# A change to a kernel

A Trainium2 kernel in Tile for eight cores. Each change is traced through the code before it is run; then its result is given, and at the end why.

## The inputs

From the reference program:

~~~python
kernel_name = 'mk_sandwich_d1_jaxref_r4_d56d23'
~~~

The reference program's inputs, by name, type and shape, before any split over the cores:

~~~text
L0_attn_x: bfloat16 [4, 1024, 512]
L0_attn_Wq: bfloat16 [512, 512]
L0_attn_Wk: bfloat16 [512, 128]
L0_attn_Wv: bfloat16 [512, 128]
L0_attn_Wo: bfloat16 [512, 512]
L0_ffn_gate_w: bfloat16 [64, 512]
L0_ffn_gate_up_proj: bfloat16 [64, 512, 384]
L0_ffn_down_proj: bfloat16 [64, 192, 512]
L0_ffn_shared_gate_w: bfloat16 [384, 512]
L0_ffn_shared_up_w: bfloat16 [384, 512]
L0_ffn_shared_down_w: bfloat16 [512, 384]
~~~

## The kernel

This version passes the check below. Lines that stand in the diff are not repeated here, as marked.

~~~python
import numpy as np
import concourse.bass as bass
import concourse.tile as tile
from concourse import mybir
from concourse.kernels.custom_comms.mesh import tile_mesh_allgather_device, tile_mesh_alltoall_device
G = [list(range(8))]
W8 = ("core_a", "core_b", "hbm")
BF = mybir.dt.bfloat16
F32 = mybir.dt.float32
I32 = mybir.dt.int32
U32 = mybir.dt.uint32
ALU = mybir.AluOpType
ACTF = mybir.ActivationFunctionType
AX = mybir.AxisListType
NB, S, D, E, CAP, I_, SI = 4, 1024, 512, 64, 128, 192, 384
T = NB * S
EPS = 1e-5
def input_shard_spec():
    return {
        "L0_attn_x": (None, W8, None),
        "L0_attn_Wq": (None, W8),
        "L0_attn_Wk": (None, W8),
        "L0_attn_Wv": (None, W8),
        "L0_ffn_gate_up_proj": (W8, None, None),
        "L0_ffn_down_proj": (W8, None, None),
    }
def _tables():
    import ml_dtypes
    bf = ml_dtypes.bfloat16
    inv = 1.0 / 10000.0 ** (np.arange(8, dtype=np.float32) / 8)
    fr = np.outer(np.arange(S, dtype=np.float32), inv)
    c, s = np.cos(fr), np.sin(fr)
    rope = np.zeros((128, S), np.float32)
    for h in range(4):
        for d in range(16):
            rope[32 * h + d] = c[:, d // 2]
            rope[32 * h + 16 + d] = (-1.0 if d % 2 == 0 else 1.0) * s[:, d // 2]
    ident = np.eye(128, dtype=np.float32)
    tri = (np.arange(128)[:, None] <= np.arange(128)[None, :]).astype(np.float32)
    rep = np.zeros((128, 128), np.float32)
    for r in range(32):
        for cc in range(128):
            rep[r, cc] = 1.0 if r % 16 == cc % 16 else 0.0
    selb = np.zeros((128, 8, 128), np.float32)
    for e in range(8):
        for a in range(16):
            for b in range(8):
                selb[e * 16 + a, b, 8 * a + b] = 1.0
    diag = np.zeros((128, 8, 8), np.float32)
    for e in range(8):
        diag[e * 16:(e + 1) * 16, e, :] = 1.0
    iota16 = np.tile(np.arange(16, dtype=np.float32)[None], (128, 1))
    big = np.concatenate([ident, tri, rep, selb.reshape(128, -1), diag.reshape(128, -1), iota16], 1).astype(bf)
    small = np.zeros((128, 40), np.float32)
    small[:, 0] = np.arange(128)
    small[:, 1] = T + 128 + np.arange(128)
    small[:, 8:40] = (np.arange(32) + 1)[None]
    return rope.astype(bf), big, small
def kernel(tc: tile.TileContext, ins: dict, outs: list) -> None:
    nc = tc.nc
    x, wq, wk, wv = (ins["L0_attn_" + k] for k in ("x", "Wq", "Wk", "Wv"))
    wo = ins["L0_attn_Wo"]
    gw, gup, dwn = ins["L0_ffn_gate_w"], ins["L0_ffn_gate_up_proj"], ins["L0_ffn_down_proj"]
    sg, su, sd = ins["L0_ffn_shared_gate_w"], ins["L0_ffn_shared_up_w"], ins["L0_ffn_shared_down_w"]
    out = outs[0][:, :, :].rearrange("b (r p) d -> b p r d", p=128)
    rope_np, big_np, small_np = _tables()
    rope_d = nc.inline_tensor(rope_np, name="rope_tab")
    big_d = nc.inline_tensor(big_np, name="big_tab")
    small_d = nc.inline_tensor(small_np, name="small_tab")
# ... lines 70 to 76 stand in the diff
        tc.tile_pool(name="dram", bufs=1, space=bass.MemoryType.DRAM) as dp,
    ):
# ... lines 79 to 128 stand in the diff
        nc.gpsimd.tensor_copy(wav[:, :, 0:16], wqv)
        nc.gpsimd.tensor_copy(wav[:, :, 16:32:2], wqv[:, :, 1:16:2])
        nc.gpsimd.tensor_copy(wav[:, :, 17:32:2], wqv[:, :, 0:16:2])
        nc.gpsimd.tensor_copy(wb[:, :, 0:16], wks[:])
# ... lines 133 to 151 stand in the diff
            nc.vector.bn_stats(st[:], src)
# ... lines 153 to 178 stand in the diff
                nc.tensor.transpose(ps[:, k, :], src[:, 128 * k:128 * k + 128], ident)
            o = wp.tile([128, 4, 128], BF, name=name)
# ... lines 181 to 261 stand in the diff
            mv, r = lnstats(ps[:], "lna")
# ... lines 263 to 276 stand in the diff
                nc.tensor.matmul(pg[:], xT[:, k, :], gwT[:, k, :], start=(k == 0), stop=(k == 3))
            lg = wp.tile([128, E + 2], F32, name="lg")
            nc.vector.memset(lg[:, E:E + 2], -3.0e38)
            nc.vector.tensor_copy(lg[:, 0:E], pg[:])
            m8 = wp.tile([128, 8], F32, name="m8")
            nc.vector.max(m8[:], lg[:, 0:E])
            nm = wp.tile([128, 1], F32, name="nm")
            nc.vector.tensor_scalar(nm[:], m8[:, 0:1], -1.0, None, ALU.mult)
            ex = wp.tile([128, E], F32, name="ex")
            es = wp.tile([128, 1], F32, name="es")
            nc.scalar.activation(ex[:], lg[:, 0:E], ACTF.Exp, bias=nm[:], accum_out=es[:])
            nc.vector.memset(m8[:, 6:8], -3.0e38)
            lr = wp.tile([128, E + 2], F32, name="lr")
            nc.vector.match_replace(lr[:], m8[:], lg[:], 3.0e38)
            mw = wp.tile([128, 8, 16], BF, name="mw")
            lrv = lr[:, 0:E].rearrange("p (r e) -> p r e", r=8)
            nc.vector.tensor_scalar(mw[:, :, 0:8], lrv, 1.0e38, None, ALU.is_ge)
            rs = wp.tile([128, 1], F32, name="rs")
            nc.vector.reciprocal(rs[:], es[:])
# ... lines 296 to 308 stand in the diff
            th = wp.tile([128, 3, 128], F32, name="th", bufs=1)
            nc.scalar.activation(th[:], pgt[:], ACTF.Tanh, scale=0.5)
            tg = wp.tile([128, 3, 128], F32, name="tg", bufs=1)
# ... lines 312 to 425 stand in the diff
~~~

## The check

Each version is built for the chip and then run in the instruction-level simulator with its race detector on. The run must end, and the outputs must be finite and agree with the reference within bounds. A version can fail by a data race, a semaphore race, a deadlock, NaN or inf, wrong values, a read of memory that it has not written, or a refusal by the build. The simulator fills memory that was never written with NaN and refuses most reads of bytes that still belong to an earlier tile. Tile gives a tile its slot at its first write; tiles of one tag take their slots in the order in which the code first writes them, while other ready work may be reordered; a deadlock over slots is found when the kernel is built.

## Change 1, to the kernel above

~~~diff
--- before.py
+++ after.py
@@ -70,7 +70,7 @@
     with (
         tc.sbuf_pool(name="const", bufs=1) as cp,
         tc.sbuf_pool(name="work", bufs=2) as wp,
-        tc.sbuf_pool(name="ptile", bufs=4) as pp,
+        tc.sbuf_pool(name="ptile", bufs=5) as pp,
         tc.psum_pool(name="psS", bufs=2) as psS,
         tc.psum_pool(name="psA", bufs=1) as psA,
         tc.psum_pool(name="psM", bufs=3) as psM,
@@ -79,50 +79,28 @@
         xs = cp.tile([128, NB, D], BF, name="xs")
         xv = x[:, :, :].rearrange("b p d -> p b d")
         nc.sync.dma_start(out=xs[:, 0, :], in_=xv[:, 0, :])
-        big = cp.tile([128, big_np.shape[1]], BF, name="big")
-        nc.scalar.dma_start(out=big[:], in_=big_d[:, :])
+        NCB = big_np.shape[1]
+        big = cp.tile([128, NCB], BF, name="big")
+        nc.scalar.dma_start(out=big[:, 0:384], in_=big_d[:, 0:384])
+        wqs = cp.tile([128, 4, 64], BF, name="wqs")
+        nc.scalar.dma_start(out=wqs[:], in_=wq[:, :].rearrange("(k p) c -> p k c", p=128))
+        for b in range(1, NB):
+            nc.sync.dma_start(out=xs[:, b, :], in_=xv[:, b, :])
         ident, tri, rep = big[:, 0:128], big[:, 128:256], big[0:32, 256:384]
         selb = big[:, 384:384 + 1024].rearrange("p (b s) -> p b s", b=8)
         diag = big[:, 1408:1408 + 64]
         iota16 = big[:, 1472:1488]
-        wqs = cp.tile([128, 4, 64], BF, name="wqs")
-        nc.sync.dma_start(out=wqs[:], in_=wq[:, :].rearrange("(k p) c -> p k c", p=128))
         wks = cp.tile([128, 4, 16], BF, name="wks")
-        nc.sync.dma_start(out=wks[:], in_=wk[:, :].rearrange("(k p) c -> p k c", p=128))
+        nc.scalar.dma_start(out=wks[:], in_=wk[:, :].rearrange("(k p) c -> p k c", p=128))
         wb = cp.tile([128, 4, 48], BF, name="wb")
-        nc.sync.dma_start(out=wb[:, :, 32:48], in_=wv[:, :].rearrange("(k p) c -> p k c", p=128))
+        nc.scalar.dma_start(out=wb[:, :, 32:48], in_=wv[:, :].rearrange("(k p) c -> p k c", p=128))
         rope = cp.tile([128, S], BF, name="rope")
         nc.scalar.dma_start(out=rope[:], in_=rope_d[:, :])
-        nc.sync.dma_start(out=xs[:, 1:4, :], in_=xv[:, 1:4, :])
-        small = cp.tile([128, 40], F32, name="small")
-        nc.scalar.dma_start(out=small[:], in_=small_d[:, :])
-        wos = cp.tile([128, 4, D], BF, name="wos")
-        nc.sync.dma_start(out=wos[:], in_=wo[:, :].rearrange("(k p) c -> p k c", p=128))
-        gws = cp.tile([64, D], BF, name="gws")
-        nc.sync.dma_start(out=gws[:], in_=gw[:, :])
-        sgs = cp.tile([128, 3, D], BF, name="sgs")
-        nc.sync.dma_start(out=sgs[:], in_=sg[:, :].rearrange("(c p) d -> p c d", p=128))
-        sus = cp.tile([128, 3, D], BF, name="sus")
-        nc.sync.dma_start(out=sus[:], in_=su[:, :].rearrange("(c p) d -> p c d", p=128))
-        sds = cp.tile([128, 4, SI], BF, name="sds")
-        nc.sync.dma_start(out=sds[:], in_=sd[:, :].rearrange("(c p) d -> p c d", p=128))
-        gus = cp.tile([128, 8, 4, SI], BF, name="gus")
-        dns = cp.tile([96, 8, 2, D], BF, name="dns")
-        for e in range(8):
-            nc.sync.dma_start(out=gus[:, e], in_=gup[e, :, :].rearrange("(k p) c -> p k c", p=128))
-            nc.sync.dma_start(out=dns[:, e], in_=dwn[e, :, :].rearrange("(k p) c -> p k c", p=96))
-        mhalf = cp.tile([128, 1], F32, name="mhalf")
+        ropk = cp.tile([48, S], BF, name="ropk")
+        nc.scalar.dma_start(out=ropk[0:32, :], in_=rope_d[0:32, :])
+        mhalf = cp.tile([128, 4], F32, name="mhalf")
         nc.gpsimd.memset(mhalf[:], -0.5)
-        ones = cp.tile([128, 128], BF, name="ones")
-        nc.gpsimd.memset(ones[:], 1.0)
-        zer = cp.tile([128, 4, D], BF, name="zer")
-        nc.gpsimd.memset(zer[:], 0.0)
-        vps = []
-        for b in range(NB):
-            vp = cp.tile([128, 8, 32], BF, name=f"vp{b}")
-            nc.gpsimd.memset(vp[:], 0.0)
-            nc.gpsimd.memset(vp[:, :, 16:17], 1.0)
-            vps.append(vp)
+        nc.vector.memset(ropk[32:48, :], 1.0)
         wa = cp.tile([128, 4, 4, 32], BF, name="wa")
         wqv = wqs[:].rearrange("p k (h d) -> p (k h) d", h=4)
         wav = wa[:].rearrange("p k h d -> p (k h) d")
@@ -133,19 +111,14 @@
         nc.gpsimd.tensor_copy(wb[:, :, 16:32:2], wks[:, :, 1:16:2])
         nc.gpsimd.tensor_copy(wb[:, :, 17:32:2], wks[:, :, 0:16:2])
         xtab = dp.tile([T + 128, D], BF, name="xtab")
-        ptab = dp.tile([T + 128, D], BF, name="ptab")
-        nc.scalar.dma_start(out=xtab[T:T + 128, :], in_=zer[:, 0, :])
-        for i in range(8):
-            nc.scalar.dma_start(
-                out=ptab[512 * i:512 * (i + 1), :].rearrange("(k p) d -> p k d", p=128), in_=zer[:])
-        nc.scalar.dma_start(out=ptab[T:T + 128, :], in_=zer[:, 0, :])
+        ptabs = [dp.tile([T + 128, D], BF, name="ptab0"), dp.tile([T + 128, D], BF, name="ptab1")]
         def misc(shape, dt):
             return psM.tile(shape, dt, name="m", tag="m")
-        def rstd(stats_mv, n, name):
+        def rstd(var, n, name):
             r = wp.tile([128, n], F32, name=name)
             ve = wp.tile([128, n], F32, name=name + "e")
-            nc.gpsimd.tensor_scalar(ve[:], stats_mv, EPS, None, ALU.add)
-            nc.gpsimd.tensor_tensor(r[:], ve[:], mhalf[:].to_broadcast([128, n]), ALU.pow)
+            nc.vector.tensor_scalar(ve[:], var, EPS, None, ALU.add)
+            nc.gpsimd.tensor_tensor(r[:], ve[:], mhalf[:, 0:n], ALU.pow)
             return r
         def lnstats(src, name):
             st = wp.tile([128, 6], F32, name=name + "s")
@@ -153,26 +126,6 @@
             mv = wp.tile([128, 2], F32, name=name + "mv")
             nc.vector.bn_aggr(mv[:], st[:])
             return mv, rstd(mv[:, 1:2], 1, name + "r")
-        sgT = cp.tile([128, 4, SI], BF, name="sgT")
-        suT = cp.tile([128, 4, SI], BF, name="suT")
-        sdT = cp.tile([128, 3, D], BF, name="sdT")
-        gwT = cp.tile([128, 4, E], BF, name="gwT")
-        def weights_T():
-            for src, dst in ((sgs, sgT), (sus, suT)):
-                for k in range(4):
-                    ps = misc([128, 3, 128], BF)
-                    for c in range(3):
-                        nc.tensor.transpose(ps[:, c, :], src[:, c, 128 * k:128 * k + 128], ident)
-                    nc.vector.tensor_copy(dst[:, k, :], ps[:].rearrange("p c t -> p (c t)"))
-            for k in range(3):
-                ps = misc([128, 4, 128], BF)
-                for c in range(4):
-                    nc.tensor.transpose(ps[:, c, :], sds[:, c, 128 * k:128 * k + 128], ident)
-                nc.vector.tensor_copy(sdT[:, k, :], ps[:].rearrange("p c t -> p (c t)"))
-            ps = misc([128, 4, 64], BF)
-            for k in range(4):
-                nc.tensor.transpose(ps[:, k, :], gws[:, 128 * k:128 * k + 128], ident[0:64, 0:64])
-            nc.vector.tensor_copy(gwT[:], ps[:])
         def transpose4(src, name):
             ps = misc([128, 4, 128], BF)
             for k in range(4):
@@ -181,81 +134,169 @@
             nc.vector.tensor_copy(o[:], ps[:])
             return o
         state = [dict() for _ in range(NB)]
-        def prologue(b):
-            st = state[b]
+        def ln_gather(b):
             mv, r = lnstats(xs[:, b, :], "ln1")
             xn = wp.tile([128, D], BF, name="xn")
             nc.vector.tensor_scalar(xn[:], xs[:, b, :], mv[:, 0:1], r[:], ALU.subtract, ALU.mult)
             xT = transpose4(xn, "xT")
-            xall = wp.tile([128, 8, 512], BF, name="xall", tag="b8", bufs=3)
+            xall = wp.tile([128, 8, 512], BF, name="xall", tag="b8", bufs=4)
             tile_mesh_allgather_device(tc, xall[:], xT[:].rearrange("p k t -> p (k t)"),
                                        "R p f -> S p R f", replica_groups=G)
-            xa = xall[:].rearrange("p r (k t) -> p k r t", k=4)
+            state[b]["xall"] = xall
+        for b in range(NB):
+            ln_gather(b)
+        def gate(dst, src):
+            nc.gpsimd.tensor_copy(dst, src)
+        xl = state[3]["xall"]
+        small = cp.tile([128, 40], F32, name="small")
+        nc.scalar.dma_start(out=small[:], in_=small_d[:, :])
+        wos = cp.tile([128, 4, D], BF, name="wos")
+        gws = cp.tile([64, D], BF, name="gws")
+        sgs = [pp.tile([128, D], BF, name=f"sg{c}", tag="xg", bufs=10) for c in range(3)]
+        sus = [pp.tile([128, D], BF, name=f"su{c}", tag="xg", bufs=10) for c in range(3)]
+        sds = [pp.tile([128, SI], BF, name=f"sd{c}", tag="xg", bufs=10) for c in range(4)]
+        gus = cp.tile([128, 8, 4, SI], BF, name="gus")
+        dns = cp.tile([96, 8, 2, D], BF, name="dns")
+        zer = cp.tile([128, 1, D], BF, name="zer")
+        gate(big[:, 384:386], xl[:, 7, 0:2])
+        nc.sync.dma_start(out=big[:, 384:NCB], in_=big_d[:, 384:NCB])
+        gate(gws[:, 0:2], xl[0:64, 7, 0:2])
+        nc.sync.dma_start(out=gws[:], in_=gw[:, :])
+        for c in range(3):
+            gate(sgs[c][:, 0:2], xl[:, 7, 0:2])
+            nc.sync.dma_start(out=sgs[c][:], in_=sg[128 * c:128 * c + 128, :])
+        for c in range(3):
+            gate(sus[c][:, 0:2], sgs[c][:, 0:2])
+            nc.sync.dma_start(out=sus[c][:], in_=su[128 * c:128 * c + 128, :])
+        for c in range(4):
+            gate(sds[c][:, 0:2], sus[c % 3][:, 0:2])
+            nc.sync.dma_start(out=sds[c][:], in_=sd[128 * c:128 * c + 128, :])
+        gate(wos[:, 0, 0:2], sds[0][:, 0:2])
+        nc.sync.dma_start(out=wos[:], in_=wo[:, :].rearrange("(k p) c -> p k c", p=128))
+        ones = cp.tile([128, 128], BF, name="ones")
+        nc.gpsimd.memset(ones[:], 1.0)
+        vps = []
+        for b in range(NB):
+            vp = cp.tile([128, 8, 32], BF, name=f"vp{b}")
+            nc.gpsimd.memset(vp[:], 0.0)
+            nc.gpsimd.memset(vp[:, :, 16:17], 1.0)
+            vps.append(vp)
+        nc.gpsimd.memset(zer[:], 0.0)
+        def expert_loads():
+            prev = wos[:, 0, 0:2]
+            for e in range(8):
+                gate(gus[:, e, 0, 0:2], prev)
+                nc.sync.dma_start(out=gus[:, e], in_=gup[e, :, :].rearrange("(k p) c -> p k c", p=128))
+                gate(dns[:, e, 0, 0:2], gus[0:96, e, 0, 0:2])
+                nc.sync.dma_start(out=dns[:, e], in_=dwn[e, :, :].rearrange("(k p) c -> p k c", p=96))
+                prev = gus[:, e, 0, 0:2]
+            nc.gpsimd.tensor_scalar(zer[:, 0, 0:2], prev, 0.0, 0.0, ALU.min, ALU.max)
+            nc.sync.dma_start(out=xtab[T:T + 128, :], in_=zer[:, 0, :])
+            for r, (b0, nb) in enumerate(rounds):
+                for i in range(2 * b0, 2 * (b0 + nb)):
+                    nc.sync.dma_start(
+                        out=ptabs[r][512 * i:512 * (i + 1), :].rearrange("(k p) d -> p k d", p=128), in_=zer[:].to_broadcast([128, 4, D]))
+                nc.sync.dma_start(out=ptabs[r][T:T + 128, :], in_=zer[:, 0, :])
+        sgT = cp.tile([128, 4, SI], BF, name="sgT")
+        suT = cp.tile([128, 4, SI], BF, name="suT")
+        sdT = cp.tile([128, 3, D], BF, name="sdT")
+        gwT = cp.tile([128, 4, E], BF, name="gwT")
+        def weights_T():
+            ps = misc([128, 4, 64], BF)
+            for k in range(4):
+                nc.tensor.transpose(ps[:, k, :], gws[:, 128 * k:128 * k + 128], ident[0:64, 0:64])
+            nc.vector.tensor_copy(gwT[:], ps[:])
+            for src, dst in ((sgs, sgT), (sus, suT)):
+                for k in range(4):
+                    ps = misc([128, 3, 128], BF)
+                    for c in range(3):
+                        nc.tensor.transpose(ps[:, c, :], src[c][:, 128 * k:128 * k + 128], ident)
+                    nc.vector.tensor_copy(dst[:, k, :], ps[:].rearrange("p c t -> p (c t)"))
+            for k in range(3):
+                ps = misc([128, 4, 128], BF)
+                for c in range(4):
+                    nc.tensor.transpose(ps[:, c, :], sds[c][:, 128 * k:128 * k + 128], ident)
+                nc.vector.tensor_copy(sdT[:, k, :], ps[:].rearrange("p c t -> p (c t)"))
+        def qkv(b):
+            st = state[b]
+            xa = st["xall"][:].rearrange("p r (k t) -> p k r t", k=4)
             qp = wp.tile([128, S], BF, name="qp")
             kb = wp.tile([48, S], BF, name="kb")
             kp = wp.tile([128, S], BF, name="kp")
+            st["qp"], st["kp"] = qp, kp
             for n in range(2):
                 sl = slice(512 * n, 512 * n + 512)
+                pb = misc([48, 512], F32)
+                for k in range(4):
+                    nc.tensor.matmul(pb[:].rearrange("p (r t) -> p r t", r=4), wb[:, k, :],
+                                     xa[:, k, 4 * n:4 * n + 4, :], start=(k == 0), stop=(k == 3))
+                nc.vector.tensor_tensor(kb[:, sl], pb[:], ropk[:, sl], ALU.mult)
                 ps = misc([128, 512], F32)
                 for k in range(4):
                     nc.tensor.matmul(ps[:].rearrange("p (r t) -> p r t", r=4), wa[:, k].rearrange("p h d -> p (h d)"),
                                      xa[:, k, 4 * n:4 * n + 4, :], start=(k == 0), stop=(k == 3))
                 nc.vector.tensor_tensor(qp[:, sl], ps[:], rope[:, sl], ALU.mult)
-                ps = misc([48, 512], F32)
-                for k in range(4):
-                    nc.tensor.matmul(ps[:].rearrange("p (r t) -> p r t", r=4), wb[:, k, :],
-                                     xa[:, k, 4 * n:4 * n + 4, :], start=(k == 0), stop=(k == 3))
-                nc.vector.tensor_tensor(kb[0:32, sl], ps[0:32, :], rope[0:32, sl], ALU.mult)
-                nc.vector.tensor_copy(kb[32:48, sl], ps[32:48, :])
-                ps = misc([128, 512], F32)
-                nc.tensor.matmul(ps[:], rep, kb[0:32, sl], start=True, stop=True)
-                nc.vector.tensor_copy(kp[:, sl], ps[:])
-            ps = misc([128, 8, 16], F32)
-            for j in range(8):
-                nc.tensor.matmul(ps[:, j, :], kb[32:48, 128 * j:128 * j + 128], ident[32:48, 32:48],
-                                 start=True, stop=True)
-            nc.vector.tensor_copy(vps[b][:, :, 0:16], ps[:])
-            st["qp"], st["kp"] = qp, kp
-            st["on"] = wp.tile([128, 8, 4, 16], BF, name="on")
-        def attention(b, I):
+                pk = misc([128, 512], F32)
+                nc.tensor.matmul(pk[:], rep, kb[0:32, sl], start=True, stop=True)
+                nc.vector.tensor_copy(kp[:, sl], pk[:])
+                pv = misc([128, 4, 16], F32)
+                for j in range(4):
+                    jj = 4 * n + j
+                    nc.tensor.matmul(pv[:, j, :], kb[32:48, 128 * jj:128 * jj + 128], ident[32:48, 32:48],
+                                     start=True, stop=True)
+                nc.vector.tensor_copy(vps[b][:, 4 * n:4 * n + 4, 0:16], pv[:])
+        steps = []
+        for b in range(NB):
+            for J in range(4):
+                js = [2 * J, 2 * J + 1] + list(range(2 * J))
+                for n, j in enumerate(js):
+                    steps.append((b, J, j, n == 0, n == len(js) - 1))
+        accs = {}
+        def s_exp(b, J, j, first, last):
             st = state[b]
-            qp, kp, on = st["qp"], st["kp"], st["on"]
-            acc = psA.tile([128, 512], F32, name="acc")
-            nj = 4 * I + 4
-            for j in range(nj):
-                qo = 128 * max(0, j - 4 * I)
-                for hp in range(2):
-                    sp = psS.tile([128, 2, 512], F32, name="sp")
-                    for hh in range(2):
-                        h = 2 * hp + hh
-                        hs = slice(32 * h, 32 * h + 32)
-                        nc.tensor.matmul(sp[:, hh, qo:512], kp[hs, 128 * j:128 * j + 128],
-                                         qp[hs, 512 * I + qo:512 * I + 512], start=True, stop=True)
-                    pt = pp.tile([128, 2, 512], BF, name="pt")
-                    nc.scalar.activation(pt[:, :, qo:512], sp[:, :, qo:512], ACTF.Exp, scale=0.25)
-                    if j >= 4 * I:
-                        nc.gpsimd.tensor_tensor(pt[:, :, qo:qo + 128], pt[:, :, qo:qo + 128],
-                                                tri.unsqueeze(1).to_broadcast([128, 2, 128]), ALU.mult)
-                    for hh in range(2):
-                        h = 2 * hp + hh
-                        nc.tensor.matmul(acc[32 * h:32 * h + 32, qo:512], vps[b][:, j, :], pt[:, hh, qo:512],
-                                         start=(j == 0), stop=(j == nj - 1), skip_group_check=True)
-            asb = wp.tile([128, 512], BF, name="asb")
+            qp, kp = st["qp"], st["kp"]
+            qo = 128 if j == 2 * J + 1 else 0
+            sp = psS.tile([128, 4, 256], F32, name="sp", tag="sp")
+            for h in (0, 2, 1, 3):
+                hs = slice(32 * h, 32 * h + 32)
+                nc.tensor.matmul(sp[:, h, qo:256], kp[hs, 128 * j:128 * j + 128],
+                                 qp[hs, 256 * J + qo:256 * J + 256], start=True, stop=True)
+            pt = pp.tile([128, 4, 256], BF, name="pt")
+            nc.scalar.activation(pt[:, :, qo:256], sp[:, :, qo:256], ACTF.Exp, scale=0.25)
+            if j >= 2 * J:
+                nc.gpsimd.affine_select(pt[:, :, qo:qo + 128], pt[:, :, qo:qo + 128], [[0, 4], [1, 128]],
+                                        ALU.is_ge, 0.0, base=0, channel_multiplier=-1)
+            return pt, qo
+        def pv_step(b, J, j, first, last, pt, qo):
+            if first:
+                accs[(b, J)] = psA.tile([128, 256], F32, name="acc", tag="acc")
+            acc = accs[(b, J)]
+            for h in range(4):
+                nc.tensor.matmul(acc[32 * h:32 * h + 32, qo:256], vps[b][:, j, :], pt[:, h, qo:256],
+                                 start=first, stop=last, skip_group_check=True)
+            if not last:
+                return
+            if "on" not in state[b]:
+                state[b]["on"] = wp.tile([128, 8, 4, 16], BF, name="on")
+            on = state[b]["on"]
+            asb = wp.tile([128, 256], BF, name="asb")
             nc.vector.tensor_copy(asb[:], acc[:])
-            ps = misc([128, 4, 4, 32], F32)
-            for i in range(4):
+            ps = misc([128, 2, 4, 32], F32)
+            for i in range(2):
                 nc.tensor.matmul(ps[:, i].rearrange("p h d -> p (h d)"), asb[:, 128 * i:128 * i + 128], ident,
                                  start=True, stop=True)
-            rc = wp.tile([128, 4, 4, 1], F32, name="rc")
+            rc = wp.tile([128, 2, 4, 1], F32, name="rc")
             nc.vector.reciprocal(rc[:], ps[:, :, :, 16:17])
-            nc.vector.tensor_tensor(on[:, 4 * I:4 * I + 4], ps[:, :, :, 0:16],
-                                    rc[:].to_broadcast([128, 4, 4, 16]), ALU.mult)
+            nc.vector.tensor_tensor(on[:, 2 * J:2 * J + 2], ps[:, :, :, 0:16],
+                                    rc[:].to_broadcast([128, 2, 4, 16]), ALU.mult)
+            if J == 3:
+                of = wp.tile([128, 8, 64], BF, name="of")
+                tile_mesh_alltoall_device(tc, of[:], on[:].rearrange("p i h d -> p i (h d)"), replica_groups=G)
+                state[b]["of"] = of
         mws = cp.tile([128, NB, 8, 16], BF, name="mws")
         def post(b):
             st = state[b]
-            of = wp.tile([128, 8, 64], BF, name="of")
-            tile_mesh_alltoall_device(tc, of[:], st["on"][:].rearrange("p i h d -> p i (h d)"), replica_groups=G)
-            oT = transpose4(of[:].rearrange("p r f -> p (r f)"), "oT")
+            oT = transpose4(st["of"][:].rearrange("p r f -> p (r f)"), "oT")
             ps = misc([128, 512], F32)
             for k in range(4):
                 nc.tensor.matmul(ps[:], oT[:, k, :], wos[:, k, :], start=(k == 0), stop=(k == 3))
@@ -263,14 +304,14 @@
             z = cp.tile([128, D], F32, name=f"z{b}")
             nc.vector.scalar_tensor_tensor(z[:], ps[:], r[:], xs[:, b, :], ALU.mult, ALU.add)
             mr = cp.tile([128, 1], F32, name=f"mr{b}")
-            nc.vector.tensor_tensor(mr[:], mv[:, 0:1], r[:], ALU.mult)
+            nc.gpsimd.tensor_tensor(mr[:], mv[:, 0:1], r[:], ALU.mult)
             mv2, r2 = lnstats(z[:], "lnb")
             xn2 = wp.tile([128, D], BF, name="xn2")
             nc.vector.tensor_scalar(xn2[:], z[:], mv2[:, 0:1], r2[:], ALU.subtract, ALU.mult)
             st["z"], st["mr"] = z, mr
             tile_mesh_allgather_device(
                 tc, xtab[S * b:S * b + S, :].rearrange("(r p) f -> p r f", p=128), xn2[:],
-                "R p f -> S p R f", replica_groups=G)
+                "R p f -> S p R f", replica_groups=G, stream="x")
             xT = transpose4(xn2, "x2T")
             pg = misc([128, E], F32)
             for k in range(4):
@@ -296,13 +337,18 @@
             nc.vector.scalar_tensor_tensor(mw[:, :, 8:16], ex[:].rearrange("p (r e) -> p r e", r=8), rs[:],
                                            mw[:, :, 0:8], ALU.mult, ALU.mult)
             tile_mesh_alltoall_device(tc, mws[:, b], mw[:], replica_groups=G)
+            st["x2T"] = xT
+        def shared_up(b):
+            st = state[b]
+            xT = st["x2T"]
             hs = cp.tile([128, 3, 128], BF, name=f"hs{b}")
             pgt = misc([128, 3, 128], F32)
-            put = misc([128, 3, 128], F32)
             for c in range(3):
                 for k in range(4):
                     nc.tensor.matmul(pgt[:, c, :], sgT[:, k, 128 * c:128 * c + 128], xT[:, k, :],
                                      start=(k == 0), stop=(k == 3))
+            put = misc([128, 3, 128], F32)
+            for c in range(3):
                 for k in range(4):
                     nc.tensor.matmul(put[:, c, :], suT[:, k, 128 * c:128 * c + 128], xT[:, k, :],
                                      start=(k == 0), stop=(k == 3))
@@ -312,114 +358,167 @@
             nc.vector.scalar_tensor_tensor(tg[:], th[:], 1.0, pgt[:], ALU.add, ALU.mult)
             nc.vector.scalar_tensor_tensor(hs[:], tg[:], 0.5, put[:], ALU.mult, ALU.mult)
             st["hs"] = hs
-        def routing(b0, nb):
-            nt = 8 * nb
-            M = mws[:, b0:b0 + nb].rearrange("p b r c -> p (b r) c")
-            C = misc([128, nt, 8], F32)
+        rounds = [(0, 3), (3, 1)]
+        msum = [None]
+        def route_batch(b):
+            st = state[b]
+            M = mws[:, b]
+            C = misc([128, 8, 8], F32)
             nc.tensor.matmul(C[:], tri, M[:, :, 0:8], start=True, stop=False, skip_group_check=True)
-            for t in range(nt - 1):
-                n = nt - 1 - t
-                nc.tensor.matmul(C[:, t + 1:nt, :], ones[:], M[:, t:t + 1, 0:8].to_broadcast([128, n, 8]),
-                                 start=False, stop=(t == nt - 2), skip_group_check=True)
-            pos = wp.tile([128, nt, 8], I32, name="pos", bufs=1)
+            if b:
+                nc.tensor.matmul(C[:], ones[:], msum[0][:].unsqueeze(1).to_broadcast([128, 8, 8]),
+                                 start=False, stop=False, skip_group_check=True)
+            for t in range(7):
+                n = 7 - t
+                nc.tensor.matmul(C[:, t + 1:8, :], ones[:], M[:, t:t + 1, 0:8].to_broadcast([128, n, 8]),
+                                 start=False, stop=(t == 6), skip_group_check=True)
+            pos = wp.tile([128, 8, 8], I32, name="pos")
             nc.vector.tensor_tensor(pos[:], C[:], M[:, :, 0:8], ALU.mult)
             nc.vector.tensor_scalar(pos[:], pos[:], 1, None, ALU.subtract)
-            hi_i = wp.tile([128, nt, 8], I32, name="hii", bufs=1)
-            lo_i = wp.tile([128, nt, 8], I32, name="loi", bufs=1)
-            nc.vector.tensor_scalar(hi_i[:], pos[:], 3, None, ALU.arith_shift_right)
-            nc.vector.tensor_scalar(lo_i[:], pos[:], 7, None, ALU.bitwise_and)
-            hi = wp.tile([128, nt, 8], BF, name="hib", bufs=1)
-            lo = wp.tile([128, nt, 8], BF, name="lob", bufs=1)
-            nc.vector.tensor_scalar(hi[:], hi_i[:], 20, None, ALU.min)
-            nc.vector.tensor_copy(lo[:], lo_i[:])
-            HI = wp.tile([128, nt * 8, 16], BF, name="HI", bufs=1)
-            nc.vector.tensor_tensor(HI[:], hi[:].rearrange("p t e -> p (t e)").unsqueeze(2).to_broadcast([128, nt * 8, 16]),
-                                    iota16.unsqueeze(1).to_broadcast([128, nt * 8, 16]), ALU.is_equal)
-            LO = wp.tile([128, nt * 8, 8], BF, name="LO", bufs=1)
-            nc.vector.tensor_tensor(LO[:], lo[:].rearrange("p t e -> p (t e)").unsqueeze(2).to_broadcast([128, nt * 8, 8]),
-                                    iota16[:, 0:8].unsqueeze(1).to_broadcast([128, nt * 8, 8]), ALU.is_equal)
-            LV = wp.tile([128, nt, 3, 8, 8], BF, name="LV", bufs=1)
-            LOt = LO[:].rearrange("p (t e) b -> p t (e b)", t=nt)
+            hl_i = wp.tile([128, 2, 64], I32, name="hli")
+            pf = pos[:].rearrange("p t e -> p (t e)")
+            nc.vector.tensor_scalar(hl_i[:, 0], pf, 3, None, ALU.arith_shift_right)
+            nc.vector.tensor_scalar(hl_i[:, 1], pf, 7, None, ALU.bitwise_and)
+            hl = wp.tile([128, 2, 64], BF, name="hl")
+            nc.vector.tensor_copy(hl[:], hl_i[:])
+            HI = wp.tile([128, 64, 16], BF, name="HI", bufs=3)
+            nc.vector.tensor_tensor(HI[:], hl[:, 0].unsqueeze(2).to_broadcast([128, 64, 16]),
+                                    iota16.unsqueeze(1).to_broadcast([128, 64, 16]), ALU.is_equal)
+            LO = wp.tile([128, 64, 8], BF, name="LO")
+            nc.vector.tensor_tensor(LO[:], hl[:, 1].unsqueeze(2).to_broadcast([128, 64, 8]),
+                                    iota16[:, 0:8].unsqueeze(1).to_broadcast([128, 64, 8]), ALU.is_equal)
+            LV = wp.tile([128, 8, 3, 8, 8], BF, name="LV", bufs=3)
+            LOt = LO[:].rearrange("p (t e) b -> p t (e b)", t=8)
             nc.vector.tensor_tensor(LV[:, :, 0].rearrange("p t e b -> p t (e b)"), LOt,
-                                    small[:, 8 + 8 * b0:8 + 8 * b0 + nt].unsqueeze(2).to_broadcast([128, nt, 64]), ALU.mult)
+                                    small[:, 8 + 8 * b:16 + 8 * b].unsqueeze(2).to_broadcast([128, 8, 64]), ALU.mult)
             nc.vector.tensor_scalar(LV[:, :, 1].rearrange("p t e b -> p t (e b)"), LOt, small[:, 0:1], None, ALU.mult)
-            nc.vector.tensor_tensor(LV[:, :, 2], LO[:].rearrange("p (t e) b -> p t e b", t=nt),
-                                    M[:, :, 8:16].unsqueeze(3).to_broadcast([128, nt, 8, 8]), ALU.mult)
+            nc.vector.tensor_tensor(LV[:, :, 2], LO[:].rearrange("p (t e) b -> p t e b", t=8),
+                                    M[:, :, 8:16].unsqueeze(3).to_broadcast([128, 8, 8, 8]), ALU.mult)
+            st["HI"], st["LV"] = HI, LV
+            if b + 1 < NB:
+                with nc.allow_low_precision("counts up to 32 are exact in bf16"):
+                    ms = wp.tile([128, 8], BF, name="ms")
+                    nc.vector.tensor_reduce(ms[:], M[:, :, 0:8].rearrange("p t e -> p e t"), AX.X, ALU.add)
+                    if b:
+                        nc.vector.tensor_tensor(ms[:], ms[:], msum[0][:], ALU.add)
+                msum[0] = ms
+        def slots(b0, nb):
             Gp = misc([128, 3, 64], F32)
-            HIt = HI[:].rearrange("p (t e) a -> p t (e a)", t=nt)
-            for t in range(nt):
-                nc.tensor.matmul(Gp[:], HIt[:, t, :], LV[:, t].rearrange("p v e b -> p v (e b)"),
-                                 start=(t == 0), stop=(t == nt - 1))
-            gm = wp.tile([128, 3, 64], BF, name="gm", bufs=1)
+            n = 0
+            for b in range(b0, b0 + nb):
+                HIt = state[b]["HI"][:].rearrange("p (t e) a -> p t (e a)", t=8)
+                LV = state[b]["LV"]
+                for t in range(8):
+                    nc.tensor.matmul(Gp[:], HIt[:, t, :], LV[:, t].rearrange("p v e b -> p v (e b)"),
+                                     start=(n == 0), stop=(n == 8 * nb - 1))
+                    n += 1
+            gm = wp.tile([128, 3, 64], BF, name="gm")
             nc.vector.tensor_tensor(gm[:], Gp[:], diag.unsqueeze(1).to_broadcast([128, 3, 64]), ALU.mult)
             R = misc([128, 3, 8], F32)
             gmv = gm[:].rearrange("p v (e b) -> p b v e", b=8)
             for bb in range(8):
                 nc.tensor.matmul(R[:], selb[:, bb, :], gmv[:, bb], start=(bb == 0), stop=(bb == 7))
-            rs = wp.tile([128, 3, 8], F32, name="rsb", bufs=1)
+            rs = wp.tile([128, 3, 8], F32, name="rsb")
             nc.vector.tensor_copy(rs[:], R[:])
-            inv = wp.tile([128, 8], F32, name="inv", bufs=1)
+            inv = wp.tile([128, 8], F32, name="inv")
             nc.vector.tensor_scalar(inv[:], rs[:, 0], 0.5, small[:, 1:2], ALU.is_lt, ALU.mult)
-            ia = wp.tile([128, 8], F32, name="ia", bufs=1)
+            ia = wp.tile([128, 8], F32, name="ia")
             nc.vector.scalar_tensor_tensor(ia[:], rs[:, 0], 128.0, rs[:, 1], ALU.mult, ALU.add)
-            idx = wp.tile([128, 8], U32, name="idx", bufs=1)
+            idx = wp.tile([128, 8], U32, name="idx")
             nc.vector.scalar_tensor_tensor(idx[:], ia[:], -128.0, inv[:], ALU.add, ALU.add)
-            wsl = wp.tile([128, 8], F32, name="wsl", bufs=1)
+            wsl = wp.tile([128, 8], F32, name="wsl")
             nc.vector.tensor_scalar(wsl[:], rs[:, 2], 0.5, None, ALU.mult)
-            return idx, wsl
-        def experts(idx, wsl):
+            xgs = []
             for e in range(8):
-                xg = pp.tile([128, D], BF, name="xg", bufs=3)
+                xg = pp.tile([128, D], BF, name="xg", tag="xg", bufs=10)
                 nc.gpsimd.indirect_dma_start(xg[:], None, xtab[:, :], bass.IndirectOffsetOnAxis(ap=idx[:, e:e + 1], axis=0))
-                xgT = transpose4(xg, "xgT")
-                ps = misc([96, 4, 128], F32)
-                for c in range(4):
-                    for k in range(4):
-                        nc.tensor.matmul(ps[:, c, :], gus[:, e, k, 96 * c:96 * c + 96], xgT[:, k, :],
-                                         start=(k == 0), stop=(k == 3))
-                th = wp.tile([96, 2, 128], F32, name="eth")
-                nc.scalar.activation(th[:], ps[:, 0:2, :], ACTF.Tanh, scale=0.5)
-                tg = wp.tile([96, 2, 128], F32, name="etg")
-                nc.vector.scalar_tensor_tensor(tg[:], th[:], 1.0, ps[:, 0:2, :], ALU.add, ALU.mult)
-                hd = wp.tile([96, 2, 128], BF, name="ehd")
-                nc.vector.tensor_tensor(hd[:], tg[:], ps[:, 2:4, :], ALU.mult)
-                po = misc([128, 512], F32)
-                for c in range(2):
-                    nc.tensor.matmul(po[:], hd[:, c, :], dns[:, e, c, :], start=(c == 0), stop=(c == 1))
-                eo = pp.tile([128, D], BF, name="eo", bufs=2)
-                nc.vector.tensor_scalar(eo[:], po[:], wsl[:, e:e + 1], None, ALU.mult)
-                nc.gpsimd.indirect_dma_start(ptab[:, :], bass.IndirectOffsetOnAxis(ap=idx[:, e:e + 1], axis=0),
-                                             eo[:], None, compute_op=ALU.add)
-        def final(b):
+                xgs.append(xg)
+            return idx, wsl, xgs
+        def expert(r, e, sl, tail):
+            idx, wsl, xgs = sl
+            xgT = transpose4(xgs[e], "xgT")
+            if tail:
+                sp = psS.tile([128, 2, 512], F32, name="spx", tag="sp")
+                ps = sp[0:96, 0, :].rearrange("p (c t) -> p c t", c=4)
+                po = sp[:, 1, :]
+            else:
+                pst = misc([96, 4, 128], F32)
+                ps = pst[:]
+            for c in range(4):
+                for k in range(4):
+                    nc.tensor.matmul(ps[:, c, :], gus[:, e, k, 96 * c:96 * c + 96], xgT[:, k, :],
+                                     start=(k == 0), stop=(k == 3))
+            th = wp.tile([96, 2, 128], F32, name="eth")
+            nc.scalar.activation(th[:], ps[:, 0:2, :], ACTF.Tanh, scale=0.5)
+            tg = wp.tile([96, 2, 128], F32, name="etg")
+            nc.vector.scalar_tensor_tensor(tg[:], th[:], 1.0, ps[:, 0:2, :], ALU.add, ALU.mult)
+            hd = wp.tile([96, 2, 128], BF, name="ehd")
+            nc.vector.tensor_tensor(hd[:], tg[:], ps[:, 2:4, :], ALU.mult)
+            if not tail:
+                pot = misc([128, 512], F32)
+                po = pot[:]
+            for c in range(2):
+                nc.tensor.matmul(po, hd[:, c, :], dns[:, e, c, :], start=(c == 0), stop=(c == 1))
+            eo = pp.tile([128, D], BF, name="eo", bufs=3)
+            if tail:
+                nc.scalar.activation(eo[:], po, ACTF.Copy, scale=wsl[:, e:e + 1])
+            else:
+                nc.vector.tensor_scalar(eo[:], po, wsl[:, e:e + 1], None, ALU.mult)
+            nc.gpsimd.indirect_dma_start(ptabs[r][:, :], bass.IndirectOffsetOnAxis(ap=idx[:, e:e + 1], axis=0),
+                                         eo[:], None, compute_op=ALU.add)
+        def final(r, b):
             st = state[b]
-            pr = wp.tile([128, 8, D], BF, name="pr", tag="b8", bufs=3)
-            tile_mesh_alltoall_device(tc, pr[:], ptab[S * b:S * b + S, :].rearrange("(r p) f -> p r f", p=128),
-                                      replica_groups=G)
+            pr = wp.tile([128, 8, D], BF, name="pr", tag="b8", bufs=4)
+            tile_mesh_alltoall_device(tc, pr[:], ptabs[r][S * b:S * b + S, :].rearrange("(r p) f -> p r f", p=128),
+                                      replica_groups=G, stream="f")
             ps = misc([128, 512], F32)
             for k in range(3):
                 nc.tensor.matmul(ps[:], st["hs"][:, k, :], sdT[:, k, :], start=(k == 0), stop=False)
-            for r in range(8):
-                nc.tensor.matmul(ps[:], ident, pr[:, r, :], start=False, stop=(r == 7))
-            mv, r = lnstats(ps[:], "lnf")
+            for q in range(8):
+                nc.tensor.matmul(ps[:], ident, pr[:, q, :], start=False, stop=(q == 7))
+            mv, rr = lnstats(ps[:], "lnf")
             y = wp.tile([128, D], F32, name="y")
-            nc.vector.scalar_tensor_tensor(y[:], ps[:], r[:], st["z"][:], ALU.mult, ALU.add)
+            nc.vector.scalar_tensor_tensor(y[:], ps[:], rr[:], st["z"][:], ALU.mult, ALU.add)
             cc = wp.tile([128, 1], F32, name="cc")
-            nc.vector.scalar_tensor_tensor(cc[:], mv[:, 0:1], r[:], st["mr"][:], ALU.mult, ALU.add)
+            nc.vector.scalar_tensor_tensor(cc[:], mv[:, 0:1], rr[:], st["mr"][:], ALU.mult, ALU.add)
             yo = wp.tile([128, D], BF, name="yo")
             nc.vector.tensor_scalar(yo[:], y[:], cc[:], None, ALU.subtract)
-            ya = wp.tile([128, 8, D], BF, name="ya", tag="b8", bufs=3)
-            tile_mesh_allgather_device(tc, ya[:], yo[:], "R p f -> S p R f", replica_groups=G)
+            ya = wp.tile([128, 8, D], BF, name="ya", tag="b8", bufs=4)
+            tile_mesh_allgather_device(tc, ya[:], yo[:], "R p f -> S p R f", replica_groups=G, stream="f")
             nc.sync.dma_start(out=out[b], in_=ya[:])
-        prologue(0)
-        prologue(1)
-        weights_T()
-        for b in range(NB):
-            if b >= 1 and b + 1 < NB:
-                prologue(b + 1)
-            attention(b, 0)
-            attention(b, 1)
-            post(b)
-        idx, wsl = routing(0, NB)
-        experts(idx, wsl)
-        for b in range(NB):
-            final(b)
+        sl1 = []
+        fill = {
+            (0, 2): [expert_loads],
+            (0, 8): [lambda: qkv(1)],
+            (0, 14): [weights_T],
+            (1, 3): [lambda: post(0)],
+            (1, 8): [lambda: qkv(2)],
+            (1, 12): [lambda: shared_up(0), lambda: route_batch(0)],
+            (2, 3): [lambda: post(1)],
+            (2, 8): [lambda: qkv(3)],
+            (2, 12): [lambda: shared_up(1), lambda: route_batch(1)],
+            (3, 3): [lambda: post(2)],
+            (3, 6): [lambda: route_batch(2), lambda: sl1.append(slots(0, 3)), lambda: shared_up(2)],
+        }
+        for e in range(8):
+            fill[(3, 9 + e)] = [lambda e=e: expert(0, e, sl1[0], False)]
+        qkv(0)
+        pend = []
+        for i, stp in enumerate(steps):
+            pend.append((stp, s_exp(*stp)))
+            if len(pend) > 1:
+                s0, p0 = pend.pop(0)
+                pv_step(*s0, *p0)
+            for f in fill.get((stp[0], i - 20 * stp[0]), []):
+                f()
+        for s0, p0 in pend:
+            pv_step(*s0, *p0)
+        post(3)
+        for b in range(3):
+            final(0, b)
+        route_batch(3)
+        sl2 = slots(3, 1)
+        shared_up(3)
+        for e in range(8):
+            expert(1, e, sl2, True)
+        final(1, 3)
~~~

### Trace

1. Hunks in order.
 - Pools: `pt` goes from 4 to 5 slots.
 - Loads: they split over the sync and scalar queues, `big` arrives in two parts, `ropk` [48, S] is new, and `mhalf` becomes [128, 4]. `ptab` becomes `ptabs[0..1]`.
 - `rstd`: the add moves to VectorE.
 - All four layernorm gathers come first, with `b8` at 4 slots. Gated loads follow. `sgs`, `sus` and `sds` move to tag `xg`, 10 slots.
 - `qkv`: `kb` is one multiply by `ropk`, and V is transposed per half.
 - Attention: query blocks of 256, `sp` [128,4,256], `affine_select` mask, one `acc` per (b, J).
 - `post`, `shared_up`, `route_batch`, `slots`, `expert` and `final` are split. There are two rounds, new `stream` arguments, and a `fill` schedule.

2. PSUM space. `sp` holds 4·256·4 = 4096 bytes, so 2 banks, times 2 slots = 4. `acc` holds 1024 bytes, padded to 1 bank. `m` takes 3. The sum is 8, exactly full. `spx` [128,2,512] is also 4096 bytes and shares tag `sp`.

3. SBUF space, in bytes per partition with 32-byte padding.
 - const: xs 4096, big 2976, wqs/wks/wb 1024, rope and ropk 4096, mhalf 32, wa 1024, small 160, wos 4096, gws 1024, gus 24576, dns 16384, zer 1024, ones 256, vps 2048, transposed weights 9728, mws 1024, z and mr 8320, hs 3072. Sum 84960.
 - work: norm scalars 1024; xn, xT and b8 36864; qp, kb and kp 12288; on, of, asb, rc and oT 7232; xn2 and x2T 4096; router 2432; th and tg 3072; route tiles 19520; slot tiles 1216; expert tiles 7168; final tiles 6208. Sum 101120.
 - ptile: 5·2048 + 10·1024 + 3·1024 = 23552.
 - Total 209632, against about 208 KiB. It fits by about 3,200, provided the communication helpers, whose bodies are not printed, take no more than that.

4. Gated loads. `gate(sgs[c][:, 0:2], xl[:, 7, 0:2])` writes two columns, then the DMA overwrites the whole tile. First writes fill `xg` as 3+3+4 = 10 slots. `sus` gates read `sgs` and `sds` gates read `sus`, both after their loads. No cycle arises, because `xl` comes from the earlier gathers. `zer[:, 0, 0:2]` gets min(x, 0) then max(·, 0) = 0 for finite weights, so the zero row survives.

5. Names. `expert_loads` uses `rounds`, which is defined later in the text but before the call at (0, 2). Round 0 zeroes rows 0..3071 of `ptabs[0]`, and round 1 zeroes rows 3072..4095 of `ptabs[1]`; both zero rows T..T+127. Empty slots give 0 − 128 + T + 128 + p = T + p, which is covered.

6. QKV. `ropk[0:32]` repeats the table's first head and `ropk[32:48]` is 1.0, so V passes through unchanged. `pb`, `ps`, `pk` and `pv` rotate through three `m` slots, each read before the fourth request needs its slot. V's matmuls all use partitions 32–47, one row tile.

7. Attention order. For J = 0, js = [0, 1]; for J = 3, js = [6, 7, 0..5]. The first has qo = 0 with `start=first` and covers all 256 columns. The second has qo = 128 and adds to the right half. The mask keeps column − partition ≥ 0, the same as `tri`. Heads write different quadrants of `acc`, so their starts do not clear one another. The next `acc` comes after `asb` is copied.

8. Score matmuls. The loop is `for h in (0, 2, 1, 3)`, with `kp[hs, ...]` and `qp[hs, ...]` on partitions 32h..32h+31 and output `sp[:, h, qo:256]`. Head h starts at byte 1024·h: heads 0 and 1 lie in the first bank, heads 2 and 3 in the second. The old `sp[:, hh, qo:512]` gave each head its own 2 KiB bank.

9. Are heads 0 and 1 ordered apart? They have K = 32 at row tiles 0 and 32. The order is head 0, head 2, head 1, so one matmul into the other bank stands between. The Trainium skill's TensorE page says row tiles run concurrently, with starts about 4 ns apart. At 256 columns head 0 streams about 107 ns at the warm clock, so head 1 can be writing the same bank while head 0 still writes. The skill's PSUM page says that two TensorE writes from different row tiles of one tiling mode into one bank and quadrant raise a collision at four or more columns, and that software must synchronise them. Here 256 or 128 columns are written on all four quadrants.

10. Does any line close it? Both writes go to one tile from TensorE, so Tile adds queue order only, which is not enough across row tiles. No semaphore, separate tile or other-engine dependency stands between them. Completion in program order does not stop overlap in time. The pairs (0, 1) and (2, 3) remain exposed in all 80 steps, from the first. The bytes are disjoint, so a byte-only test would not see it; a bank test would.

11. Routing. `C` starts with `tri` over all columns, then adds the previous counts and tiles 0..6. `ms` holds at most 24, exact in bf16. Dropping min(hi, 20) does no harm: hi ≥ 16 or −1 still matches nothing in `iota16`. `HI` and `LV` have 3 slots for batches 0..2; batch 3 follows `slots(0, 3)`.

12. Lifetimes. `x2T`, `on`, `of`, `qp` and `kp` never need more than two live tiles. `xg` reuse follows `weights_T`. At (3, 6), `slots(0, 3)` gathers only rows of batches 0–2 or the zero rows, so the unwritten batch 3 rows are not fetched. The `stream` helpers are not printed.

13. Operands. GpSimd works on SBUF only, in `affine_select`, `mr` and the gates. The tail's `ACTF.Copy` reads PSUM with a per-partition scale, as ScalarE may. Tail `ps` and `po` lie in separate banks.

14. Weighing. Arithmetic, slots and space come out right. The one open place is heads 0/1 and 2/3 sharing a bank from different row tiles, met in the first attention step. The forecast is a PSUM bank conflict. The doubt is whether the detector judges TensorE against itself; if it does not, a pass is expected.

Verdict before the run: it fails with a data race (chance of passing: 48 in 100).

### Result

The version failed with a data race.

~~~text
concourse.bass_interp.WorkerRaceCondition: Worker process crashed during simulation: 1 (exit code 1), 2 (exit code 1), 3 (exit code 1), 4 (exit code 1), 5 (exit code 1), 6 (exit code 1), 7 (exit code 1), 8 (exit code 1)
Worker 1 raised bass_rust.PsumBankConflict: PSUM bank conflict (core 0): PE WRITE(sp_349) and the earlier PE WRITE(sp_349) both use PSUM bank 0, partitions 0-31, and nothing orders them: the earlier instruction is PE instruction #78 and engine PE is only synchronized with PE instructions through #66. PSUM collision: two Tensor Engine matmuls from different row tiles (stationary operands at SBUF partitions 0 and 32, tiling mode 32x128) write the same PSUM bank quadrant (partitions 0-127 and 0-127) without ordering. The PE array runs different row tiles of one tiling mode concurrently; on trn2 t [cut]
Prior Instruction I-350 :  PE Matmult out=[dt.float32@sp_349_set:[[1024, 128], [1, 256]]] in=[dt.bfloat16@qp_304_set:[[1024, 32], [1, 256]], dt.bfloat16@kp_306_set:[[1024, 32], [1, 128]]] start_tensor_calc=True stop_tensor_calc=True tile_size=(32, 128) tile_position=(0, 0) ldweights=False  layer=timed_kernel
Current Instruction I-352 :  PE Matmult out=[dt.float32@sp_349_set+256:[[1024, 128], [1, 256]]] in=[dt.bfloat16@qp_304_set+32768:[[1024, 32], [1, 256]], dt.bfloat16@kp_306_set+32768:[[1024, 32], [1, 128]]] start_tensor_calc=True stop_tensor_calc=True tile_size=(32, 128) tile_position=(32, 0) ldweights=False  layer=timed_kernel
Prior Instruction Traceback:
File "kernel.py", line 508, in kernel
pend.append((stp, s_exp(*stp)))
File "kernel.py", line 262, in s_exp
nc.tensor.matmul(sp[:, h, qo:256], kp[hs, 128 * j:128 * j + 128],
~~~

## Trying a fix

Steps 8 to 10 hold: I-350 is head 0 (row tile 0, offset 0) and I-352 is head 1 (row tile 32, offset 256) of `sp_349` in bank 0. PE is synchronized only through #66, so #78 is unordered. Heads 2 and 3 have the same slip.

~~~diff
--- before.py
+++ after.py
@@ -257,11 +257,13 @@
             qp, kp = st["qp"], st["kp"]
             qo = 128 if j == 2 * J + 1 else 0
-            sp = psS.tile([128, 4, 256], F32, name="sp", tag="sp")
-            for h in (0, 2, 1, 3):
-                hs = slice(32 * h, 32 * h + 32)
-                nc.tensor.matmul(sp[:, h, qo:256], kp[hs, 128 * j:128 * j + 128],
-                                 qp[hs, 256 * J + qo:256 * J + 256], start=True, stop=True)
             pt = pp.tile([128, 4, 256], BF, name="pt")
-            nc.scalar.activation(pt[:, :, qo:256], sp[:, :, qo:256], ACTF.Exp, scale=0.25)
+            for hp in range(2):
+                sp = psS.tile([128, 2, 512], F32, name="sp", tag="sp")
+                for hh in range(2):
+                    h = 2 * hp + hh
+                    hs = slice(32 * h, 32 * h + 32)
+                    nc.tensor.matmul(sp[:, hh, qo:256], kp[hs, 128 * j:128 * j + 128],
+                                     qp[hs, 256 * J + qo:256 * J + 256], start=True, stop=True)
+                nc.scalar.activation(pt[:, 2 * hp:2 * hp + 2, qo:256], sp[:, :, qo:256], ACTF.Exp, scale=0.25)
             if j >= 2 * J:
                 nc.gpsimd.affine_select(pt[:, :, qo:qo + 128], pt[:, :, qo:qo + 128], [[0, 4], [1, 128]],
~~~

Each head's scores now start a 2 KiB bank of their own, and a slot of `sp` is rewritten only after its exponential has read it. Two slots of 2 banks still make 4, so PSUM stays at 8, and SBUF is unchanged. `pt` is filled by two disjoint writes before the mask. The risk is a second fault in the unprinted stream helpers, the gated loads or the two-round tables, which the first attention step hid; a pass is the likelier outcome. Chance of passing: 72 in 100.

The patched version passed the check.

The pass confirms that the shared bank was the fault and that the slots, space and later phases stand; the patched version was not run on a chip. The patch cures the fault: each row tile writes its own bank. It gives up the single exponential per step and leaves half of each `sp` bank unused, and one step now fills both `sp` slots. The printed code shows no other place to mend.

## Why change 1 failed

The rule is in the message and on the PSUM and TensorE pages of the Trainium skill: row tiles of one tiling mode run concurrently, and two of them may not write one bank and quadrant without synchronisation. Queue order is not that.

Before the change, `sp[:, hh, qo:512]` gave each head a bank of its own.

The hazard is one of the chip too: such writes were measured there to raise error 1004 from four columns up, and here 128 or 256 are written. This kernel on a chip: not run.

The trace in hindsight. Steps 8 to 10 decided it, and they hold.

Step 3 left the communication helpers' space open, and step 12 the `stream` handling. The patched version leaves the SBUF tiles and the `stream` arguments as they were and passes, so both points come out right for the failing version under this check.

The result settles step 14's doubt: the detector does judge TensorE against itself, by bank and quadrant.

To carry over. When a PSUM tile is reshaped and matmuls from different row tiles write it (operands of fewer than 128 partitions, such as K=32 or K=64, at different start partitions), compute each output's byte offset. Check that no two row tiles of one tiling mode write one 2 KiB bank and quadrant unless a real wait or an explicit drain orders them; queue order, or one matmul between them, is neither.
